# A change to a kernel

A Trainium2 kernel in Tile. Each change is traced through the code before it is run; then its result is given, and at the end why.

## The reference

~~~python
import numpy as np
import jax
import jax.numpy as jnp
def _softmax(x, axis=-1):
    return jax.nn.softmax(x, axis=axis)
def _gelu(x):
    return jax.nn.gelu(x, approximate=True)
def _silu(x):
    return jax.nn.silu(x)
def _sigmoid(x):
    return jax.nn.sigmoid(x)
def _layernorm(x, axis=-1, eps=1e-05):
    m = jnp.mean(x, axis=axis, keepdims=True)
    v = jnp.var(x, axis=axis, keepdims=True)
    return (x - m) / jnp.sqrt(v + eps)
def _scatter_add(tgt, idx, src, axis=0):
    return tgt.at[idx].add(src)
def _segment_sum(src, seg, n):
    return jax.ops.segment_sum(src, seg, n)
kernel_name = 'mk_gnn_preln_d1_gnn_r8_07dfc9'
def setup_inputs(seed: int=0):
    np.random.seed(seed)
    _w = jnp.asarray
    def _rec_inputs():
        import jax
        import jax.numpy as jnp
        _gk = jax.random.key(seed)
        x = -8.776e-05 + 1 * jax.random.normal(jax.random.fold_in(_gk, 1), (2500, 256), jnp.float32)
        src = jax.random.randint(jax.random.fold_in(_gk, 2), (80000,), 0, 2500, jnp.int32)
        dst = jax.random.randint(jax.random.fold_in(_gk, 3), (80000,), 0, 2500, jnp.int32)
        _o = jnp.argsort(dst, stable=True)
        src = src[_o]
        dst = dst[_o]
        return (x, src, dst)
    x, src, dst = _rec_inputs()
    def _L0_gnn_setup():
        import jax, jax.numpy as jnp
        import numpy as np
        N = 2500
        E = 40000
        DIN = 256
        DOUT = 256
        L = 3
        def _edge_conv(x, src, dst, W, b):
            xi = x[dst]
            xj = x[src]
            m = jnp.concatenate([xi, xj - xi], axis=-1) @ W + b
            s = jax.ops.segment_sum(m, dst, num_segments=N)
            cnt = jax.ops.segment_sum(jnp.ones((dst.shape[0],), m.dtype), dst, num_segments=N)
            return s / jnp.maximum(cnt, 1.0)[:, None]
        key = jax.random.key(seed)
        ks = jax.random.split(key, 4 + 2 * L)
        x = jax.random.normal(ks[0], (N, DIN), dtype=jnp.float32)
        edge_index = jax.random.randint(ks[1], (2, E), 0, N, dtype=jnp.int64)
        scale = 0.05
        inp = {'x': x, 'edge_index': edge_index}
        din = DIN
        for l in range(L):
            inp[f'W{l}'] = jax.random.normal(ks[2 + l], (2 * din, DOUT), dtype=jnp.float32) * scale
            inp[f'b{l}'] = jnp.zeros((DOUT,), dtype=jnp.float32)
            din = DOUT
        cat_dim = DIN + L * DOUT
        inp['Wf'] = jax.random.normal(ks[2 + L], (cat_dim, DOUT), dtype=jnp.float32) * scale
        inp['bf'] = jnp.zeros((DOUT,), dtype=jnp.float32)
        return inp
    _L0_gnn_all = _L0_gnn_setup()
    _L0_gnn_in = {k: v for k, v in _L0_gnn_all.items() if k in ('W0', 'b0', 'W1', 'b1', 'W2', 'b2', 'Wf', 'bf')}
    del _L0_gnn_all
    return {'x': x, 'src': src, 'dst': dst, 'L0_gnn_W0': _L0_gnn_in['W0'], 'L0_gnn_b0': _L0_gnn_in['b0'], 'L0_gnn_W1': _L0_gnn_in['W1'], 'L0_gnn_b1': _L0_gnn_in['b1'], 'L0_gnn_W2': _L0_gnn_in['W2'], 'L0_gnn_b2': _L0_gnn_in['b2'], 'L0_gnn_Wf': _L0_gnn_in['Wf'], 'L0_gnn_bf': _L0_gnn_in['bf']}
def reference(x, src, dst, L0_gnn_W0, L0_gnn_b0, L0_gnn_W1, L0_gnn_b1, L0_gnn_W2, L0_gnn_b2, L0_gnn_Wf, L0_gnn_bf):
    import jax
    import jax.numpy as jnp
    def _L0_gnn_ref(x, edge_index, W0, b0, W1, b1, W2, b2, Wf, bf):
        import jax, jax.numpy as jnp
        import numpy as np
        N = 2500
        E = 40000
        DIN = 256
        DOUT = 256
        L = 3
        def _edge_conv(x, src, dst, W, b):
            xi = x[dst]
            xj = x[src]
            m = jnp.concatenate([xi, xj - xi], axis=-1) @ W + b
            s = jax.ops.segment_sum(m, dst, num_segments=N)
            cnt = jax.ops.segment_sum(jnp.ones((dst.shape[0],), m.dtype), dst, num_segments=N)
            return s / jnp.maximum(cnt, 1.0)[:, None]
        src, dst = (edge_index[0], edge_index[1])
        xs = [x]
        h = x
        for W, b in ((W0, b0), (W1, b1), (W2, b2)):
            h = jax.nn.relu(_edge_conv(h, src, dst, W, b))
            xs.append(h)
        cat = jnp.concatenate(xs, axis=-1)
        return cat @ Wf + bf
    edge_index = jnp.stack([src, dst])
    h = jnp.maximum(_layernorm(x, axis=-1), 0.0)
    x = x + _L0_gnn_ref(h, edge_index, L0_gnn_W0, L0_gnn_b0, L0_gnn_W1, L0_gnn_b1, L0_gnn_W2, L0_gnn_b2, L0_gnn_Wf, L0_gnn_bf)
    return x
~~~

## The kernel

This version passes the check below. Parts that the changes do not touch are left out, as marked.

~~~python
from contextlib import ExitStack
import concourse.bass as bass
import concourse.tile as tile
from concourse import mybir
from concourse.masks import make_identity
from concourse._compat import with_exitstack
F32 = mybir.dt.float32
I32 = mybir.dt.int32
AF = mybir.ActivationFunctionType
OP = mybir.AluOpType
PSUM = bass.MemoryType.PSUM
DRAM = bass.MemoryType.DRAM
@with_exitstack
def general(ctx: ExitStack, tc: tile.TileContext, x, src, dst, Ws, bs, Wf, bf, out):
    nc = tc.nc
    P = 128
    N, D = x.shape
    E = src.shape[0]
    NT = (N + P - 1) // P
    NP = NT * P
    LAST = N - (NT - 1) * P
    L = len(Ws)
    DC = D // P
    NCH = E // P
    J = 5
    NB = NCH // J
    EB = J * P
    G = 512
    NG = NP // G
# ... lines 30 to 35 left out
    const = ctx.enter_context(tc.tile_pool(name="const", bufs=1))
    dram = ctx.enter_context(tc.tile_pool(name="dram", bufs=1, space=DRAM))
# ... lines 38 to 41 left out
    at = dram.tile([CELLS + EB, 1], F32, name="at")
    build = ctx.enter_context(ExitStack())
    bpool = build.enter_context(tc.tile_pool(name="build", bufs=1))
# ... lines 45 to 80 left out
    order = bpool.tile([P, EB], I32, name="order")
    nc.gpsimd.iota(order, pattern=[[1, EB]], base=0, channel_multiplier=-1)
# ... lines 83 to 128 left out
    hT = const.tile([P, DC, NP], F32, name="hT")
    def take(l, t):
        ht = h[l % 2][:, t, :]
        pt = ps_one.tile([P, DC, P], F32, name="pt")
        for c in range(DC):
            nc.tensor.transpose(pt[:, c, :], ht[:, c * P:(c + 1) * P], ident)
        nc.scalar.copy(hT[:, :, t * P:(t + 1) * P], pt)
        pf = ps_one.tile([P, D], F32, name="pf")
        for c in range(DC):
            nc.tensor.matmul(pf, hT[:, c, t * P:(t + 1) * P], wf_sb[:, l * DC + c, :],
                             start=(c == 0), stop=(c == DC - 1))
        nc.vector.tensor_add(acc[:, t, :], acc[:, t, :], pf)
        if l == L:
            n = P if t < NT - 1 else LAST
            nc.scalar.dma_start(out[t * P:t * P + n, :], acc[:n, t, :])
# ... lines 144 to 167 left out
    stream = ctx.enter_context(tc.tile_pool(name="stream", bufs=4))
# ... lines 169 to 226 left out
def run(it):
    for _ in it:
        pass
def weave(one, n_one, two, n_two):
    i = j = 0
    while one is not None or two is not None:
        if two is None or (one is not None and i * n_two <= j * n_one):
            if next(one, DONE) is DONE:
                one = None
            i += 1
        else:
            if next(two, DONE) is DONE:
                two = None
# ... lines 240 to 244 left out
def by_windows(ctx: ExitStack, tc: tile.TileContext, x, src, dst, Ws, bs, Wf, bf, out, missing):
    nc = tc.nc
    PE, DVE, ACT, POOL, SP = nc.tensor, nc.vector, nc.scalar, nc.gpsimd, nc.sync
    PEo, DVEo, POOLo, ACTo, SPo = (InOrder(tc, e) for e in (PE, DVE, POOL, ACT, SP))
    P = 128
    N, D = x.shape
    E = src.shape[0]
    NT = (N + P - 1) // P
    NP = NT * P
    LAST = N - (NT - 1) * P
    L = len(Ws)
    DC = D // P
    R = E // P
    W = 6
    CH = 2
    S = 8
    CAP = CH * P
    KEEP = 3
    FROM = KEEP - 1
# ... lines 264 to 270 left out
    NB = NT * W
    N0 = NT * KEEP
    N1 = NT * (W - FROM)
    BW = 4
    TURN = 2
    REP = 2
    AHEAD = 4
    GWS = []
    while sum(GWS) < NW:
        GWS.append(min(84, NW - sum(GWS)))
    G = max(GWS) * W
    GS = G
    NG = len(GWS)
    Q = NT // 2
    BY_TURNS = [k for b in range(0, NT, 5) for i in (0, 1) for k in range(b + i, b + 5, 2)]
    assert NT == 2 * Q
    PAD = 96
    assert W <= S - 2 and NT * S <= 256
# ... lines 289 to 292 left out
    assert E == P * R and N <= NV <= NP and BW * NB <= 512 and G <= 512 and CAP <= 256
    assert E + P < 2 ** 24 and LAST <= PAD < P - 1 and D == DC * P
    const = ctx.enter_context(tc.tile_pool(name="const", bufs=1))
    dram = ctx.enter_context(tc.tile_pool(name="wdram", bufs=1, space=DRAM))
    wpool = ctx.enter_context(tc.tile_pool(name="wpool", bufs=2))
    first_layer = ctx.enter_context(ExitStack())
    early = first_layer.enter_context(tc.tile_pool(name="early", bufs=1))
    hot = first_layer.enter_context(tc.tile_pool(name="hot", bufs=2))
    head = [ctx.enter_context(ExitStack()) for _ in range(2)]
    ps_z = head[0].enter_context(tc.tile_pool(name="ps_z", bufs=4, space=PSUM, side="right"))
    ps_t = head[1].enter_context(tc.tile_pool(name="ps_t", bufs=2, space=PSUM))
    ps = [head[1].enter_context(tc.tile_pool(name="ps_c", bufs=2, space=PSUM))]
    def bank():
        return ps[-1].tile([P, 512], F32, name="bank")
    acc = const.tile([P, NT, D], F32, name="acc")
    hT = const.tile([P, DC, NP], F32, name="hT")
    zh = const.tile([P, 2, Q * D + 32], F32R, name="zh")
    zl = const.tile([P, 2, Q * D + 32], F32R, name="zl")
    key_m = early.tile([P, NW + 1, CH, REP], BF16, name="key_m")
    key_n = early.tile([P, NW + 1, CH, REP], BF16, name="key_n")
# ... lines 313 to 319 left out
    iota_m = const.tile([P, P], BF16, name="iota_m")
    iota_n = const.tile([P, NB], BF16, name="iota_n")
    deg = const.tile([P, WG, W + 1], F32, name="deg")
    gsum = const.tile([P, WG, W + 5], F32, name="gsum")
    nc_ = const.tile([P, W + 2], F32, name="nc_")
    deg_b = const.tile([P, WG, W + 1], BF16, name="deg_b")
    below = const.tile([P, CH, WG], F32, name="below")
    back_b = const.tile([P, P + 1], BF16, name="back_b")
    const.tile([P, 16], F32, name="between")
# ... lines 329 to 335 stand in the diff
    pp = pre.enter_context(tc.tile_pool(name="pre", bufs=1))
    pw = pre.enter_context(tc.tile_pool(name="prework", bufs=2))
    shift = pp.tile([P, P + 1], F32, name="shift")
    ident = shift[:, :P]
    def tile_of(z, t):
        return z[:, t % 2, t // 2 * D:(t // 2 + 1) * D]
    def pair_of(z, q):
        return z[:, :, q * D:(q + 1) * D]
    dst_rows = dst.rearrange("(p c) -> p c", p=P)
# ... lines 345 to 353 left out
    load_x(SPo, *chunks[0])
    load_x(SPo, *chunks[1])
    ws = [None] * L
    wfs = [None] * (L + 1)
    raws = [None] * (L + 1)
    raw_pools = [pp]
    def new_raw(l):
        raws[l] = raw_pools[-1].tile([P, DC, 2, D], F32, name="wbf", bufs=1)
    def load_wb(l, queue=SP):
        if raws[l] is None:
            new_raw(l)
        ws[l] = (wts[l] if l == 1 else wpool.tile([P, DC, D], F32, name="wt")), raws[l][:, :, 0, :]
        queue.dma_start(ws[l][1], Ws[l][D:2 * D, :].rearrange("(c p) d -> p c d", p=P))
    wts = [None] * L
    def load_wt(l, queue=SP):
        queue.dma_start(wts[l] if l == 1 else ws[l][0], Ws[l][0:D, :].rearrange("(c p) d -> p c d", p=P))
    def load_wf(l, queue=SP):
        if l == L:
# ... lines 372 to 376 left out
    load_wf(0, SPo)
    load_x(SPo, *chunks[3])
    load_x(SPo, *chunks[4])
    load_wt(0, SPo)
    line_i = pp.tile([P, 1], I32, name="line_i")
    lim_i = pp.tile([P, WG], I32, name="lim_i")
    POOLo.iota(line_i[:, 0:1], pattern=[[0, 1]], base=W, channel_multiplier=W)
    POOLo.iota(lim_i[:, 1:], pattern=[[WB * W, WG - 1]], base=FIRST * W, channel_multiplier=W)
    limr_i = pp.tile([P, WG * P], I32, name="limr_i")
    POOLo.iota(limr_i.rearrange("p (i n) -> p i n", n=P), pattern=[[WB * W, WG], [W, P]], base=(FIRST - WB) * W, channel_multiplier=0)
    POOLo.iota(limr_i[:, :P], pattern=[[W, P]], base=W, channel_multiplier=0)
    POOLo.memset(limr_i[:, FIRST:FIRST + 1], 0)
    row_i = pp.tile([P, MORE], I32, name="row_i")
    POOLo.iota(row_i, pattern=[[0, MORE]], base=-P, channel_multiplier=1)
# ... lines 391 to 425 left out
        for _ in range(cold[0]):
# ... lines 427 to 430 left out
    after = pp.tile([P, 1], F32, name="after")
# ... lines 432 to 467 left out
        DVEo.tensor_scalar(behind, limr_i, after, None, op0=OP.is_gt)
        DVEo.scalar_tensor_tensor(pick, limr_i, first, behind, op0=OP.is_gt, op1=OP.subtract)
# ... lines 470 to 536 left out
    def key_copy(i, q):
        n0, n1 = 1 if i else 0, min(P if i else FIRST + 1, NW + 1 - BLOCKS[i])
        to = (key_m, key_n)[q]
# ... lines 540 to 544 left out
    def degrees(i):
# ... lines 546 to 554 left out
        for a0, b0, n in ((0, 0, W - FROM), (W - FROM, W, KEEP)):
            to, of = deg[:, i, a0:a0 + n], gsum[:, i, b0:b0 + n + 2]
# ... lines 557 to 565 left out
        for c0, c1 in ((0, 4), (4, W)):
            pc = bank()
            for c in range(c0, c1):
                to = pc[:, (c - c0) * P:(c - c0) * P + n]
# ... lines 570 to 587 left out
        DVEo.reduce_sum(found, fewer, axis=mybir.AxisListType.X)
# ... lines 589 to 609 left out
                sts[t] = pw.tile([P, 6], F32, name="st", bufs=3)
# ... lines 611 to 640 left out
    def product(q, w):
        to = pz[q, w is wfs[0]] = warmed(ps_z.tile([P, DC * D], F32, name="pz"))
# ... lines 643 to 671 left out
    def group_of(g):
        return sum(GWS[:g]) * W, GWS[g] * W
    def touched(g):
        c0, n = group_of(g)
# ... lines 676 to 678 left out
    windows = [(g, s, min(BW, GWS[g] - s)) for g in range(NG) for s in range(0, GWS[g], BW)]
    ones_of = {}
    def compare(b):
# ... lines 682 to 684 left out
        w0 = sum(GWS[:g]) + s
        two = b > 0 and b + 1 < len(windows) and windows[b + 1][0] == g
        nb += windows[b + 1][2] if two else 0
        one_m = hot.tile([P, 2 * BW * CH, P], BF16, name="one_m", bufs=2)
        one_n = hot.tile([P, 2 * BW * (N0 + N1)], BF16, name="one_n", bufs=2)
        one_n = one_n[:, :nb * (N0 + N1)].rearrange("p (w n) -> p w n", w=nb)
        for one, iota, keys_ in (
                (one_m[:, :nb * CH, :], iota_m,
                 key_m.rearrange("p w j r -> p (w j) r")[:, CH * w0 + 1:CH * (w0 + nb) + 1, :]),
                (one_n[:, :, :N1], iota_n[:, NB - N1:], key_n[:, w0 + 1:w0 + nb + 1, 0, :]),
                (one_n[:, :, N1:], iota_n[:, :N0], key_n[:, w0:w0 + nb, 1, :])):
            to = one.rearrange("p k (m r) -> p k m r", r=REP)
            DVEo.tensor_tensor(
                to, iota.rearrange("p (m r) -> p m r", r=REP).unsqueeze(1).to_broadcast(list(to.shape)),
                keys_.unsqueeze(2).to_broadcast(list(to.shape)), op=OP.is_equal)
        ones_of[b] = one_m, one_n, one_m
        if two:
            ones_of[b + 1] = one_m[:, BW * CH:, :], one_n[:, BW:, :], one_m
# ... lines 703 to 708 left out
    def counts(b):
        done.add(b)
        _, s, nb = windows[b]
        one_m, one_n, _ = ones_of[b]
        pb = counted[b] = bank()
        for w in range(nb):
            to = pb[:, w * NB:(w + 1) * NB]
            PEo.matmul(to[:, :N0], one_m[:, w * CH, :], one_n[:, w, N1:], start=True, stop=False, skip_group_check=True)
            PEo.matmul(to[:, NB - N1:], one_m[:, w * CH + 1, :], one_n[:, w, :N1], start=False, stop=True, skip_group_check=True)
    def take_counts(b, a):
        _, s, nb = windows[b]
        ACTo.copy(
            a[:, :, s * W:(s + nb) * W].rearrange("p t (w c) -> p t w c", c=W),
            counted.pop(b)[:, :nb * NB].rearrange("p (w c t) -> p t w c", w=nb, c=W))
    def build(g, a):
        bs = [b for b in range(len(windows)) if windows[b][0] == g]
        for i in range(0, len(bs), TURN):
            for b in bs[i:i + TURN]:
                counts(b)
            for b in bs[i:i + TURN]:
                take_counts(b, a)
            top_up()
# ... lines 731 to 741 stand in the diff
        yield
    def by_count(g):
# ... lines 744 to 750 stand in the diff
        c0, n = group_of(g)
        pa = [ps_left.tile([P, 512], F32, name="bank") for _ in range(DC)]
        ways = [(o, c) for c in range(DC) for o in range(DC)]
        units = [(0, k) for k in BY_TURNS]
        for i, u in enumerate(own):
            units.insert(u + i, (1, i))
        last = {}
        for kind, i in units:
            last.update({o: (kind, i, o) for o in (range(DC) if kind == 0 else ways[i][:1])})
        for kind, i in units:
            if kind == 0:
                for o in range(DC):
                    for z in (zh, zl):
                        unit[0] = PE.matmul(pa[o][:, :n], tile_of(z, i)[:, o * P:(o + 1) * P], a[:, i, :n],
                                            start=(i == 0 and z is zh),
                                            stop=(z is zl and last[o] == (kind, i, o)))
            else:
                o, c = ways[i]
                for k in range(3 if g else 0):
                    unit[0] = PE.matmul(pa[o][:, :n], own_forms[0].parts[k][:, c, o * P:(o + 1) * P], own_parts[c][k],
                                        start=False, stop=(k == 2 and last[o] == (kind, i, o)))
                if g == 0:
                    PE.matmul(pa[o][:, :n], ws[0][0][:, c, o * P:(o + 1) * P], hT[:, c, c0:c0 + n],
                              start=False, stop=(last[o] == (kind, i, o)))
                elif i == DC - 1:
                    split_own(g, 1)
            yield
        for o in range(DC):
            ACT.activation(hT[:, o, c0:c0 + n], pa[o][:, :n], AF.Relu)
    a = new_a(0)
    acts = {
        "lim": limits, "first": find_first, "next": find_next, "pick": find_rows,
        "dstr": lambda: ACTo.copy(dst_r[:, MORE:], dst_i),
# ... lines 784 to 788 left out
        "io": small_numbers, "dg": second_chunk, "ws": lambda: DVEo.tensor_sub(ws[0][0], ws[0][0], ws[0][1]),
        "st": stats, "sq": roots, "rc": scales, "of": offsets, "nP": lambda t: normalize(t, POOLo),
        "nD": lambda t: normalize(t, DVEo), "nA": lambda t: normalize(t, ACTo), "T": turn, "R": take_turned,
        "Z": lambda q: product(q, ws[0][1]), "V": lambda q: with_b(), "H": split_high, "L": split_low,
# ... lines 793 to 796 left out
    order = """
        lim io st0 dstr first sq0 warm12 next rc0 of0 pick nA1 nP0 warm3 T0 st2 R0 pk00 pk01 sg01 st1 F0 sq2
# ... lines 799 to 814 left out
    ps_left = banks_of.enter_context(tc.tile_pool(name="ps_left", bufs=4, space=PSUM))
# ... lines 816 to 820 left out
    apools.append(second.enter_context(tc.tile_pool(name="apool1", bufs=1)))
# ... lines 822 to 828 left out
    splits, coming = {}, []
    def block():
        return ready.tile([P, 2, 512], F32R, name="block")
# ... lines 832 to 845 left out
    class Forms:
        def __init__(self, raw, rest, parts=None):
# ... lines 848 to 851 left out
        def low(self):
            for c in range(DC):
                DVEo.scalar_tensor_tensor(self.rest[c], self.raw[:, c, :], C1, self.parts[0][:, c, :].bitcast(F32),
                                            op0=OP.mult, op1=OP.subtract)
        def across(self):
            for c in range(DC):
                ACTo.activation(self.parts[1][:, c, :], self.rest[c], AF.Copy, scale=E12)
# ... lines 859 to 861 left out
        def last(self):
            for c in range(DC):
                ACTo.activation(self.parts[2][:, c, :], self.rest[c], AF.Copy, scale=1.0 / C1)
    own_forms, own_parts = [], {}
    def forms_of_own():
        parts = [hot.tile([P, DC, D], F32R, name=f"own_w{k}", bufs=1) for k in range(3)]
        f = Forms(ws[0][0], [ws[0][0][:, c, :] for c in range(DC)], parts)
        own_forms.append(f)
        for step in f.high, f.low, f.across, f.last:
            step()
            yield
        split_own(1, 0)
    def split_own(g, c):
        c0, n = group_of(g)
        h = hT[:, c, c0:c0 + n]
        high, low, across = own_parts[c] = [hot.tile([P, GS], F32R, name=f"own_h{k}", bufs=1)[:, :n] for k in range(3)]
        ACTo.activation(high, h, AF.Copy, scale=DOWN)
        DVEo.tensor_sub(low, h, high.bitcast(F32))
        DVEo.scalar_tensor_tensor(across, low.bitcast(F32), -E12, high.bitcast(F32), op0=OP.mult, op1=OP.add)
    def split_in_blocks(q, whole=True):
        two = [block().rearrange("p c n -> p (c n)") for _ in range(2)]
        return Split(q, [two[0][:, :2 * D], two[0][:, 2 * D:], two[1][:, :2 * D]], whole)
    def first_forms():
        DVEo.tensor_sub(ws[1][0], ws[1][0], ws[1][1])
        yield
        coming.append(Forms(flat(1), [flat(1)[:, c, :] for c in range(DC)]))
        coming[0].high()
        coming[0].low()
        yield
        coming[0].across()
        coming[0].last()
        yield
        for q in range(2):
            split_in_blocks(q)
            yield
    def add_bf():
        for t in range(0, NT, 5):
            DVEo.tensor_add(acc[:, t:t + 5, :], acc[:, t:t + 5, :], bf_sb.unsqueeze(1).to_broadcast([P, 5, D]))
            yield
            yield
    def raw_of_next():
        raws[1] = hot.tile([P, 2 * BW * CH, P], BF16, name="one_m", bufs=2).rearrange("p k m -> p (k m)") \
# ... lines 904 to 909 stand in the diff
        own = [NT] * 4 if g == 0 else [3, 3, 8, 8]
        if g + 1 < NG:
            a1 = new_a(g + 1)
            one = build(g + 1, a1)
            left = -(-len([b for b in windows if b[0] == g + 1]) // TURN)
            units = NT + DC * DC
            at = {(i + 1) * (units - 4) // left - 1 for i in range(left)}
            if g == 0:
                at = {2 + i * 18 // (left - 1) for i in range(left)}
                next(extra), next(extra)
            if g:
# ... lines 921 to 926 stand in the diff
            ready = ctx.enter_context(tc.tile_pool(name="ready", bufs=7, side="right"))
            extra = chain(shares(), (None for _ in range(4)), first_forms())
        for u, _ in enumerate(layer(0, g, a, own, PEo, ACTo)):
# ... lines 930 to 935 stand in the diff
                by_count(0)
            if u == NT - 1 and g + 1 < NG:
                run(extra)
                by_count(g + 1)
                if g + 2 == NG:
                    raw_of_next()
# ... lines 942 to 959 stand in the diff
    sl = late.tile([P, 2, Q * D + 32], F32R, name="sl")
    wsum = late.tile([P, 4, P], F32, name="wsum")
    M3, S5, S2, M4 = range(4)
# ... lines 963 to 970 stand in the diff
        DVEo.tensor_add(to[:, M4, :], to[:, S2, :], x[:, 2, :])
    def sums_of(z, q):
        return z[:, q % 2, q // 2 * 2 * D:(q // 2 + 1) * 2 * D]
    def times(to, split, i, forms):
        for c in range(DC):
            for k in range(3):
                PEo.matmul(to, split.parts[k][:, c, i * P:(i + 1) * P], forms.parts[k][:, c, :],
                           start=(c == 0 and k == 0), stop=(c == DC - 1 and k == 2))
    def add_to_acc(t, po):
        DVEo.scalar_tensor_tensor(acc[:, t, :], po, share[:, t:t + 1], acc[:, t, :], op0=OP.mult, op1=OP.add)
    class Nodes:
        def __init__(self, l, q):
            self.l, self.q, self.two = l, q, (2 * q, 2 * q + 1)
        def multiply(self, split, forms):
            self.banks = [bank(), bank()]
            for i in range(2):
# ... lines 987 to 993 stand in the diff
                    DVEo.scalar_tensor_tensor(part, pz, share[:, t:t + 1], brow[:, self.l % 2, :],
                                              op0=OP.mult, op1=OP.add)
                else:
                    ACTo.activation(part, pz, AF.Copy, scale=share[:, t:t + 1])
            both = self.zf.rearrange("p (h d) -> p h d", h=2)
            ACTo.copy(pair_of(zh, q), both)
            DVEo.tensor_sub(pair_of(zl, q), both, pair_of(zh, q).bitcast(F32))
# ... lines 1001 to 1008 stand in the diff
    def part_of(what, z, j):
# ... lines 1010 to 1020 stand in the diff
                SPo.dma_start(st[:, i, :, :], a_dram[g][:, 4 * c:4 * c + 4, :])
            return st
        def make(self, c, what, st, made):
            to = made[what] = block()[:, :, :GS]
            b11, b21, b12, b22 = (st[:, g, h::2, :] for g in range(2) for h in range(2))
            if what[0] == "b":
                ACTo.copy(to, {"b11": b11, "b21": b21, "b22": b22}[what])
            elif what == "r1":
                DVEo.tensor_add(b12, b11, b12)
                ACTo.copy(to, b12)
            elif what == "r2":
                DVEo.tensor_add(b22, b12, b22)
                ACTo.copy(to, b22)
            elif what == "r3":
# ... lines 1035 to 1127 stand in the diff
            for c in range(5):
                loads.append((p, c))
                made = {}
                for part, what in SEVEN:
                    steps.append((len(loads) - 1, p, c, part, what, made))
        return steps, loads
    class Stream:
        def __init__(self, l):
            self.l = l
            self.steps, self.loads = steps_of(l)
            self.loaded, self.n = [], 0
        def load(self, upto):
            while len(self.loaded) < min(upto, len(self.loads)):
                p, c = self.loads[len(self.loaded)]
                self.loaded.append(p.load(c))
# ... lines 1143 to 1156 stand in the diff
                p.multiply(c, part, what, made)
                if c == Q // 2 - 1:
# ... lines 1159 to 1164 stand in the diff
    def split(q):
        tile_ = stage.tile([P, 4 * GS], F32R, name="staged")
        Split(q, [tile_[:, k * 2 * D:(k + 1) * 2 * D] for k in range(3)])
    begun, bias = [], add_bf()
    for l in range(1, L):
# ... lines 1170 to 1204 stand in the diff
            load_wb(l + 1, SPo)
            load_wt(l + 1, SPo)
        load_wf(l + 1, SPo)
        after = orders[l + 1]
# ... lines 1209 to 1222 stand in the diff
                raw = flat(l + 1)
                coming[:] = [Forms(raw, [raw[:, c, :] if l + 1 < L else raws[L][:, c, 0, :] for c in range(DC)])]
                coming[0].high()
                coming[0].low()
            if n == 66:
# ... lines 1228 to 1238 stand in the diff
                    PEo.matmul(po[k], hT[:, c, (2 * q + k) * P:(2 * q + k + 1) * P], wfs[L][:, c, :],
                               start=(c == 0), stop=(c == DC - 1))
            else:
                times(po[k], splits[q], k, coming[0])
        for k in range(2):
            t = 2 * q + k
            add_to_acc(t, po[k])
            n = P if t < NT - 1 else LAST
            if i < Q - 4 and q < Q - 1:
                if k:
                    d = SPo.dma_start(out[(t - 1) * P:(t + 1) * P, :].rearrange("(k p) d -> p k d", p=P),
                                      acc[:, t - 1:t + 1, :])
            else:
                d = (ACTo if i >= Q - 4 and k else SPo).dma_start(out[t * P:t * P + n, :], acc[:n, t, :])
            if i == Q - 2:
# ... lines 1254 to 1256 left out
        elif i == 1:
            split_in_blocks(3)
        elif i < 4:
            split((5, 4)[i - 2])
    return near_end
def gnn_kernel(tc: tile.TileContext, x, src, dst, Ws, bs, Wf, bf, out):
    nc = tc.nc
    with tc.tile_pool(name="flag", bufs=1) as flag:
# ... lines 1265 to 1278 left out
def kernel(**inputs):
# ... lines 1280 to 1290 left out
    shape = tuple(inputs["x"].shape)
# ... lines 1292 to 1298 left out
~~~

## The check

Each version is built for the chip and then run in the instruction-level simulator with its race detector on. The run must end, and the outputs must be finite and agree with the reference within bounds. A version can fail by a data race, a semaphore race, a deadlock, NaN or inf, wrong values, a read of memory that it has not written, or a refusal by the build. The simulator fills memory that was never written with NaN and refuses most reads of bytes that still belong to an earlier tile. Tile gives a tile its slot at its first write; tiles of one tag take their slots in the order in which the code first writes them, while other ready work may be reordered; a deadlock over slots is found when the kernel is built.

## Change 1, to the kernel above

~~~diff
--- before.py
+++ after.py
@@ -329,7 +329,10 @@
     pairs = [(0, 1), (2, 3)]
     alone = NG - 1
     assert NG == 5
-    a_dram = [dram.tile([P, NT, GS], BF16, name=f"a_dram{g}") for g in range(NG)]
+    a_dram = [dram.tile([P, NT, GS], BF16, name=f"a_dram{g}") for g in range(alone)]
+    H = (GWS[alone] * W + 3) // 4 * 2
+    SECOND = slice(GWS[alone] * W - H, GWS[alone] * W)
+    lone_dram = dram.tile([P, Q, 7, H], F32, name="lone_dram")
     src_e, dst_e = (dram.tile([E + P, 1], I32, name=f"{z}_e") for z in ("src", "dst"))
     apools = [first_layer.enter_context(tc.tile_pool(name="apool0", bufs=1))]
     pre = ctx.enter_context(ExitStack())
@@ -731,11 +734,15 @@
             yield
     def finish(g, a):
         c0, n = group_of(g)
-        if n < GS:
-            DVEo.memset(a[:, :, n:].bitcast(F32), 0.0)
         ACTo.copy(a[PAD:PAD + 1, NT - 1, :n], cnt[PAD:PAD + 1, c0:c0 + n])
-        for t in range(0, NT, 5):
-            POOLo.dma_start(a_dram[g][:, t:t + 5, :], a[:, t:t + 5, :].bitcast(F32))
+        if g == alone:
+            halves = a.bitcast(F32).rearrange("p (q h) n -> p q h n", h=2)
+            for h in range(2):
+                ACTo.dma_start(lone_dram[:, :, h, :], halves[:, :, h, :H])
+            ACTo.dma_start(lone_dram[:, :, 2, :], halves[:, :, 1, SECOND])
+        else:
+            for t in range(0, NT, 5):
+                POOLo.dma_start(a_dram[g][:, t:t + 5, :], a[:, t:t + 5, :].bitcast(F32))
         if g == 0:
             for t in range(0, NT, 5):
                 add_x(t, t + 5)
@@ -744,7 +751,7 @@
         c0, n = group_of(g)
         for o in range(DC):
             DVEo.tensor_mul(hT[:, o, c0:c0 + n], hT[:, o, c0:c0 + n], cnt[:, c0:c0 + n])
-        if g > 1:
+        if 1 < g < alone:
             split_own(g, 0)
     unit = [None]
     def layer(l, g, a, own, PE=PE, ACT=ACT):
@@ -904,6 +911,28 @@
             .bitcast(F32).rearrange("p (c t d) -> p c t d", c=DC, t=2)
         load_wb(1, SPo)
         load_wf(1, SPo)
+    def sums_of_alone(a):
+        def in_two(t, n):
+            return t[:, :2 * n * H].bitcast(F32R).rearrange("p (k n) -> p k n", k=n)
+        one_m = hot.tile([P, 2 * BW * CH, P], BF16, name="one_m", bufs=2).rearrange("p k m -> p (k m)")
+        one_n = [hot.tile([P, 2 * BW * (N0 + N1)], BF16, name="one_n", bufs=2) for _ in range(2)]
+        places = [[in_two(one_m, 4)], [in_two(t, 2) for t in one_n]]
+        for q in range(Q):
+            if q == KEPT:
+                places += [[lone_sums.tile([P, 4, H], F32R, name="lone_r")] for _ in range(2)]
+            place = places[q % 2 if q < KEPT else q % 4]
+            r = [t[:, k, :] for t in place for k in range(t.shape[1])]
+            one, two = a[:, 2 * q:2 * q + 2, :H].bitcast(F32), a[:, 2 * q:2 * q + 2, SECOND].bitcast(F32)
+            DVEo.tensor_add(r[0], one[:, 0, :], two[:, 0, :])
+            DVEo.tensor_add(r[1], r[0].bitcast(F32), two[:, 1, :])
+            DVEo.tensor_sub(r[2], one[:, 0, :], r[1].bitcast(F32))
+            DVEo.tensor_add(r[3], r[1].bitcast(F32), one[:, 1, :])
+            k = 3
+            for t in place:
+                SPo.dma_start(lone_dram[:, q, k:k + t.shape[1], :], t.bitcast(F32))
+                k += t.shape[1]
+            yield
+    KEPT = 4
     extra = chain(degrees(0), finish(0, a), later_loads(), degrees(1))
     for g in range(NG):
         at = {}
@@ -921,6 +950,8 @@
                 own = [sorted(at)[j] + 1 for j in ((5, 6, 9, 10) if g == 1 else (2, 3, 7, 8))]
         else:
             second.close()
+            third = ctx.enter_context(ExitStack())
+            lone_sums = third.enter_context(tc.tile_pool(name="lone_sums", bufs=2))
             raw_pools.append(ctx.enter_context(tc.tile_pool(name="raw", bufs=1, side="right")))
             bf_sb = raw_pools[-1].tile([P, D], F32, name="bf_sb")
             SPo.dma_start(bf_sb, bass.AP(tensor=bf.tensor, offset=bf.offset, ap=[[0, P], [1, D]]))
@@ -930,6 +961,8 @@
             if u in at:
                 next(one)
             next(extra, None)
+            if g == alone and u % 2:
+                next(seven, None)
             if g == 0 and u > NT // 2 and u % 2:
                 next(extra, None)
             if g == 0 and u == NT // 2 + 1:
@@ -942,18 +975,26 @@
         run(extra)
         if g + 1 < NG:
             run(finish(g + 1, a1))
+            if g + 1 == alone:
+                seven = sums_of_alone(a1)
+                for _ in range(KEPT - 1):
+                    next(seven)
+                split_own(alone, 0)
+                next(seven)
             a = a1
         extra = chain(() if g else forms_of_own(), degrees(g + 2) if g + 2 < WG else ())
+    run(seven)
+    third.close()
     first_layer.close()
     turn_of = [0, 0]
     def next_bank(i, n):
         turn_of[i] += 1
         return (ps_right if (turn_of[i] - 1) % n < 4 else ps_left).tile([P, 512], F32, name="bank")
-    def bank():
-        return next_bank(0, 6)
+    def bank(n=4):
+        return next_bank(0, n)
     def any_bank():
         return next_bank(1, 8)
-    tmps = ctx.enter_context(tc.tile_pool(name="tmps", bufs=6))
+    tmps = ctx.enter_context(tc.tile_pool(name="tmps", bufs=3))
     stage = ctx.enter_context(tc.tile_pool(name="stage", bufs=4))
     late = ctx.enter_context(tc.tile_pool(name="late", bufs=1))
     sh = late.tile([P, 2, Q * D + 32], F32R, name="sh")
@@ -963,8 +1004,14 @@
     SEVEN = (("x", 0, 0), "b11"), (("x", 0, 1), "b21"), (("s", M4), "b22"), (("s", S5), "r1"), \
         (("s", S2), "r2"), (("s", M3), "r3"), (("x", 1, 1), "r4")
     LEAD = 5
+    halves = []
+    def two_tmps():
+        return tmps.tile([P, 8, P], F32, name="tmp")
     def tmp():
-        return tmps.tile([P, 512], F32, name="tmp")
+        if not halves:
+            t = two_tmps().rearrange("p k n -> p (k n)")
+            halves.extend((t[:, :512], t[:, 512:]))
+        return halves.pop(0)[:, :GS]
     def combine(to, x):
         DVEo.tensor_sub(to[:, M3:S5 + 1, :], x[:, 1::2, :], x[:, 0:2, :])
         DVEo.tensor_sub(to[:, S2, :], to[:, M3, :], x[:, 3, :])
@@ -987,7 +1034,8 @@
                 times(self.banks[i], split, i, forms)
         def parts(self):
             q = self.q
-            self.zf = tmp()
+            self.both = two_tmps()
+            self.zf, self.raw = (self.both[:, k:k + 4, :].rearrange("p k n -> p (k n)") for k in (0, 4))
             for i, t in enumerate(self.two):
                 part, pz = self.zf[:, i * D:(i + 1) * D], self.banks[i][:, :D]
                 if t == NT - 1:
@@ -1001,8 +1049,7 @@
             for i, t in enumerate(self.two):
                 add_to_acc(t, self.banks[i][:, D:])
         def combine(self):
-            self.raw = tmp()
-            combine(self.raw.rearrange("p (s n) -> p s n", s=4), self.zf.rearrange("p (s n) -> p s n", s=4))
+            combine(self.both[:, 4:8, :], self.both[:, 0:4, :])
         def sums(self):
             ACTo.copy(sums_of(sh, self.q), self.raw)
             DVEo.tensor_sub(sums_of(sl, self.q), self.raw, sums_of(sh, self.q).bitcast(F32))
@@ -1010,11 +1057,55 @@
         if what[0] == "x":
             return tile_of((zh, zl)[z], 2 * j + what[2])[:, what[1] * P:(what[1] + 1) * P]
         return sums_of((sh, sl)[z], j)[:, what[1] * P:(what[1] + 1) * P]
-    class Pair:
+    class Sevens:
+        def own_sum(self, i):
+            one, two, r = self.one, self.two, self.r
+            if i == 0:
+                r["r1"] = self.temp()
+                DVEo.tensor_add(r["r1"], hT[:, 0, one], hT[:, 0, two])
+            elif i == 1:
+                r["r2"] = self.temp()
+                DVEo.tensor_add(r["r2"], r["r1"], hT[:, 1, two])
+            elif i == 2:
+                r["r3"] = self.temp()
+                DVEo.tensor_sub(r["r3"], hT[:, 0, one], r["r2"])
+            elif i == 3:
+                r["r4"] = self.temp()
+                DVEo.tensor_add(r["r4"], r["r2"], hT[:, 1, one])
+        def own_factors(self, part, what):
+            one, two = self.one, self.two
+            w = ws[self.l][0][:, part[2], part[1] * P:(part[1] + 1) * P] if part[0] == "x" else wsum[:, part[1], :]
+            m = {"b11": hT[:, 0, one], "b21": hT[:, 1, one], "b22": hT[:, 1, two]}.get(what)
+            return w, self.r[what] if m is None else m
+        def take(self, what):
+            m, one, two = self.bank.pop(what), self.one, self.two
+            if what == "b11":
+                self.e1 = self.temp()
+                ACTo.copy(self.e1, m)
+            elif what == "b21":
+                DVEo.tensor_add(hT[:, 0, one], m, self.e1)
+            elif what == "b22":
+                self.f = self.temp()
+                DVEo.tensor_sub(self.f, self.e1, m)
+            elif what == "r1":
+                self.e5, self.v = self.r["r1"], self.r["r2"]
+                ACTo.copy(self.e5, m)
+                DVEo.tensor_add(self.f, m, self.f)
+            elif what == "r2":
+                DVEo.tensor_add(self.v, m, self.e1)
+                DVEo.tensor_add(hT[:, 0, two], m, self.f)
+            elif what == "r3":
+                DVEo.tensor_add(self.v, m, self.v)
+                DVEo.tensor_add(hT[:, 1, two], self.v, self.e5)
+                ACTo.activation(hT[:, :, two], hT[:, :, two], AF.Relu, scale=-1.0)
+            else:
+                DVEo.tensor_add(hT[:, 1, one], m, self.v)
+                ACTo.activation(hT[:, :, one], hT[:, :, one], AF.Relu)
+    class Pair(Sevens):
         def __init__(self, l, i):
             self.l, self.i = l, i
             self.one, self.two = (slice(c0, c0 + n) for c0, n in map(group_of, pairs[i]))
-            self.bank, self.r = {}, {}
+            self.bank, self.r, self.temp = {}, {}, tmp
         def load(self, c):
             st = stage.tile([P, 8 * GS], BF16, name="staged").rearrange("p (g t n) -> p g t n", g=2, n=GS)
             for i, g in enumerate(pairs[self.i]):
@@ -1035,93 +1126,48 @@
                 DVEo.tensor_sub(to, b11, b22)
             else:
                 DVEo.tensor_add(to, b22, b21)
-        def own_sum(self, i):
-            one, two, r = self.one, self.two, self.r
-            if i == 0:
-                r["r1"] = tmp()[:, :GS]
-                DVEo.tensor_add(r["r1"], hT[:, 0, one], hT[:, 0, two])
-            elif i == 1:
-                r["r2"] = tmp()[:, :GS]
-                DVEo.tensor_add(r["r2"], r["r1"], hT[:, 1, two])
-            elif i == 2:
-                r["r3"] = tmp()[:, :GS]
-                DVEo.tensor_sub(r["r3"], hT[:, 0, one], r["r2"])
-            elif i == 3:
-                r["r4"] = tmp()[:, :GS]
-                DVEo.tensor_add(r["r4"], r["r2"], hT[:, 1, one])
         def multiply(self, c, part, what, made):
             if c == 0:
                 self.bank[what] = any_bank()[:, :GS]
             to = self.bank[what]
             if c == Q // 2 - 1:
-                if part[0] == "x":
-                    w = ws[self.l][0][:, part[2], part[1] * P:(part[1] + 1) * P]
-                else:
-                    w = wsum[:, part[1], :]
-                m = {"b11": hT[:, 0, self.one], "b21": hT[:, 1, self.one], "b22": hT[:, 1, self.two]}.get(what)
-                PEo.matmul(to, w, self.r[what] if m is None else m, start=False, stop=False)
+                w, m = self.own_factors(part, what)
+                PEo.matmul(to, w, m, start=False, stop=False)
             for k, j in enumerate((2 * c, 2 * c + 1)):
                 for z in range(2):
                     unit[0] = PEo.matmul(to, part_of(part, z, j), made[what][:, k, :],
                                          start=(c == 0 and k == 0 and z == 0),
                                          stop=(c == Q // 2 - 1 and k == 1 and z == 1))
-        def take(self, what):
-            m, one, two = self.bank.pop(what), self.one, self.two
-            if what == "b11":
-                self.e1 = tmp()[:, :GS]
-                ACTo.copy(self.e1, m)
-            elif what == "b21":
-                DVEo.tensor_add(hT[:, 0, one], m, self.e1)
-            elif what == "b22":
-                self.f = tmp()[:, :GS]
-                DVEo.tensor_sub(self.f, self.e1, m)
-            elif what == "r1":
-                self.e5 = tmp()[:, :GS]
-                ACTo.copy(self.e5, m)
-                DVEo.tensor_add(self.f, m, self.f)
-            elif what == "r2":
-                self.v = tmp()[:, :GS]
-                DVEo.tensor_add(self.v, m, self.e1)
-                DVEo.tensor_add(hT[:, 0, two], m, self.f)
-            elif what == "r3":
-                DVEo.tensor_add(self.v, m, self.v)
-                DVEo.tensor_add(hT[:, 1, two], self.v, self.e5)
-                ACTo.activation(hT[:, :, two], hT[:, :, two], AF.Relu, scale=-1.0)
-            else:
-                DVEo.tensor_add(hT[:, 1, one], m, self.v)
-                ACTo.activation(hT[:, :, one], hT[:, :, one], AF.Relu)
-    class Alone:
+    class Alone(Sevens):
         def __init__(self, l, order):
             self.l, self.order = l, order
-            self.c0, self.n = group_of(alone)
-            self.to = [ps_left.tile([P, 512], F32, name="bank")[:, :self.n] for _ in range(DC)]
-            self.blocks = {}
-        def make(self, p):
-            q = self.order[p]
-            to = self.blocks[p] = block()
-            ACTo.copy(to[:, :, :GS], loaded[p // 2][:, q % 2 * 2:q % 2 * 2 + 2, :])
+            c0, n = group_of(alone)
+            self.one, self.two = slice(c0, c0 + H), slice(c0 + n - H, c0 + n)
+            banks = [ps_left.tile([P, 512], F32, name="bank") for _ in range(4)]
+            self.bank = {what: banks[k // 2][:, k % 2 * 256:k % 2 * 256 + H] for k, (_, what) in enumerate(SEVEN)}
+            self.blocks, self.r, self.free = {}, {}, []
+        def temp(self):
+            if not self.free:
+                t = two_tmps()
+                self.free = [t[:, 2 * k:2 * k + 2, :].rearrange("p k n -> p (k n)")[:, :H] for k in range(4)]
+            return self.free.pop(0)
+        def load(self, p):
+            st = stage.tile([P, 4 * GS], F32R, name="staged")[:, :7 * H].rearrange("p (k n) -> p k n", k=7)
+            SPo.dma_start(st.bitcast(F32), lone_dram[:, self.order[p], :, :])
+            self.blocks[p] = st
+        def own(self, i, j):
+            for k, (part, what) in list(enumerate(SEVEN))[i:j]:
+                PEo.matmul(self.bank[what], *self.own_factors(part, what), start=(k % 2 == 0), stop=False,
+                           skip_group_check=True)
         def multiply(self, p):
-            block = self.blocks.pop(p)
-            for i in range(2):
-                t = 2 * self.order[p] + i
-                for o in range(DC):
-                    for z in (zh, zl):
-                        unit[0] = PEo.matmul(self.to[o], tile_of(z, t)[:, o * P:(o + 1) * P], block[:, i, :self.n],
-                                             start=False, stop=False)
-        def own(self, o, c):
-            PEo.matmul(self.to[o], ws[self.l][0][:, c, o * P:(o + 1) * P],
-                       hT[:, c, self.c0:self.c0 + self.n], start=(c == 0), stop=(c == DC - 1))
+            st = self.blocks.pop(p)
+            for k, (part, what) in enumerate(SEVEN):
+                for z in range(2):
+                    unit[0] = PEo.matmul(self.bank[what], part_of(part, z, self.order[p]), st[:, k, :], start=False,
+                                         stop=(p == Q - 1 and z == 1), skip_group_check=True)
         def end(self):
-            for o in range(DC):
-                self.own(o, 1)
-            for o in range(DC):
-                ACTo.activation(hT[:, o, self.c0:self.c0 + self.n], self.to[o], AF.Relu)
-    loaded = {}
-    def load_alone(k, order):
-        c = order[2 * k] // 2
-        st = stage.tile([P, 8 * GS], BF16, name="staged").rearrange("p (t n) -> p t n", n=GS)[:, :4, :]
-        SPo.dma_start(st, a_dram[alone][:, 4 * c:4 * c + 4, :])
-        loaded[k] = st
+            for _, what in SEVEN:
+                self.take(what)
     def steps_of(l):
         steps, loads = [], []
         for p in Pair(l, 0), Pair(l, 1):
@@ -1143,14 +1189,16 @@
         def make(self, upto):
             while self.n < min(upto, len(self.steps)):
                 m, p, c, part, what, made = self.steps[self.n]
-                if what == "r2":
+                if what == "r2" and m:
                     next(bias, None)
                 p.make(c, what, self.loaded[m], made)
                 self.n += 1
                 if self.n == len(self.steps) or self.steps[self.n][0] != m:
                     self.load(m + 4)
-        def run(self, tick):
+        def run(self, tick, held):
             for n, (m, p, c, part, what, made) in enumerate(self.steps):
+                if n == HOLD:
+                    held()
                 self.make(n + LEAD + 1)
                 if c == 2:
                     p.own_sum([w for _, w in SEVEN].index(what) - 2)
@@ -1159,6 +1207,7 @@
                     p.take(what)
                 tick(n)
     AHEAD_H = 2
+    HOLD = 3
     PLAIN = (2, 7)
     LAG = 2
     orders = [None, list(range(Q)), [8, 9, 0, 1, 2, 3, 7, 6, 5, 4], [8, 9, 0, 1, 2, 3, 7, 6, 5, 4]]
@@ -1170,35 +1219,37 @@
         order = orders[l]
         lone = Alone(l, order)
         if l == 1:
-            load_alone(0, order)
             split(order[2])
         pending = []
         stream = Stream(l)
-        for i in range(Q + LAG):
-            if 0 < i <= Q:
-                lone.make(i - 1)
+        combine(wsum, ws[l][0].rearrange("p c (o n) -> p (c o) n", o=2))
+        for k in range(4):
+            lone.own_sum(k)
+        for i in range(Q + LAG - 1):
+            if pending:
+                pending.pop(0).sums()
             if i < Q:
-                q = order[i]
-                n = Nodes(l, q)
-                n.multiply(splits.pop(q), coming[0])
-                if i + AHEAD_H < Q and i % 2 == 1:
-                    load_alone((i + 1) // 2, order)
+                n = Nodes(l, order[i])
+                n.multiply(splits.pop(order[i]), coming[0])
                 n.parts()
                 n.combine()
-                if i + AHEAD_H < Q and order[i + AHEAD_H] not in splits:
-                    split(order[i + AHEAD_H])
                 pending.append(n)
-            if i and pending:
-                pending.pop(0).sums()
-            if 0 < i <= DC:
-                lone.own(i - 1, 0)
+            if i < 2:
+                lone.own(3 * i, 3 + 4 * i)
             if i >= LAG:
                 lone.multiply(i - LAG)
-            if i == Q - 1:
-                load_alone(Q // 2 - 1, order)
-                stream.load(3)
-        stream.make(2)
-        lone.end()
+            if i < Q:
+                lone.load(i)
+            if i + AHEAD_H < Q and order[i + AHEAD_H] not in splits:
+                split(order[i + AHEAD_H])
+            if i >= Q - AHEAD_H:
+                stream.load(i - Q + AHEAD_H + 1)
+        stream.make(3)
+        def held():
+            lone.multiply(Q - 1)
+            stream.load(4)
+            stream.make(5)
+            lone.end()
         turn_of[1] = 0
         if l + 1 < L:
             load_b(l + 1, SPo)
@@ -1209,14 +1260,10 @@
         def tick(n):
             if n == 68 and l + 1 == L:
                 begun.append(split_in_blocks(6, False))
-            if n == 3:
-                combine(wsum, ws[l][0].rearrange("p c (o n) -> p (c o) n", o=2))
             if n == 40 and l + 1 < L:
                 DVEo.tensor_sub(ws[l + 1][0], ws[l + 1][0], ws[l + 1][1])
             if n in (49, 56):
                 split(after[(n - 49) // 7])
-            if n == 63 and l + 1 < L:
-                load_alone(0, after)
             if n in ((65,) if l + 1 < L else (63, 65)):
                 split(after[2 + (65 - n) // 2])
             if n == 64:
@@ -1228,11 +1275,12 @@
                 coming[0].across()
             if n == 67:
                 coming[0].last()
-        stream.run(tick)
+        stream.run(tick, held)
     order = orders[L]
+    turn_of[0] = 0
     for i, q in enumerate(order):
-        po = bank()
-        po = [po[:, :D], bank()[:, :D] if i == Q - 1 else po[:, D:]]
+        po = bank(6)
+        po = [po[:, :D], bank(6)[:, :D] if i == Q - 1 else po[:, D:]]
         for k in range(2):
             if q in PLAIN:
                 for c in range(DC):
~~~

### Trace

1. The diff in order.
 - `a_dram` shrinks to groups 0–3. `H`, `SECOND` and `lone_dram` [P, Q, 7, H] F32 are new.
 - `finish` drops the tail memset, and the last group goes to `lone_dram` by three ACT DMAs.
 - `split_own(alone, 0)` moves.
 - `sums_of_alone` uses tags `one_m` and `one_n` and a new pool `lone_sums`.
 - `bank()` now takes 4 turns, and `tmps` becomes 3 slots of twice the size.
 - `Nodes` holds one tile, `both`. `Sevens` is shared by `Pair` and `Alone`.
 - `Alone` works on four `ps_left` banks with two products in each.
 - The layer loop, `held`, the `wsum` timing and `turn_of[0]` are rearranged.

2. Sizes. N=2500, W=6 and four groups of 84 windows give 504 columns each. With NW=417 (the least that covers N) the last group has 81 windows, so n=486. H=(486+3)//4*2=244 and `SECOND`=242:486, so the halves share columns 242 and 243. With n=504, H=252 and there is no overlap.

3. Does the overlap spoil in-place results? `take("b21")` writes `hT[:, 0, one]`, and "r2" then overwrites 242–243 with the negated value. `AF.Relu, scale=-1.0` on `two` finishes them, and the later Relu on `one` leaves a non-negative value unchanged. In half 1, "r4" overwrites 242–243 with `one`'s own result before its Relu. All own factors are read at i=0 and 1, long before `end`. The values hold.

4. Removed memset. Only the last group had n<GS. `layer` reads `a[:, i, :n]`, and the new readers stop at column n. Nothing reads the tail.

5. Algebra. `Pair.make` forms r1=b11+b12, r2=r1+b22, r3=b11-r2, r4=r2+b21, with g as the half and h as the tile parity. `sums_of_alone` forms one0+two0, +two1, one0-that, +one1: the same. The DRAM places 0,1,2 are one0, one1, two1 and 3..6 are r1..r4, which is the order of `SEVEN`. The PAD row is copied into `a` before both readers.

6. `hot` views. `one_m` holds 2048 bf16 and the view needs 2·4·244=1952. `one_n` holds 8·140=1120 and needs 976. Both also fit at H=252 (2016 and 1008).
 Slots: `raw_of_next` takes one `one_m` slot at u=19 of layer 3, the sums take the other, and the compare tiles have had their last reader in `build`. Both `one_n` slots go to the sums.
 From q=4 the places are q%4, with two `lone_sums` tiles. `lone_sums` is bound in the g==alone branch before the fifth `next(seven)`. Twelve odd units drive the six remaining steps.

7. `split_own(alone, 0)` now follows `finish`. `by_count(4)` ran at u=19, and the first reader is unit 3 of layer 4. The `own_h` slot of group 3 is free, since that layer's products are all issued.

8. Pool closing. `a` of group 4 is in `apool0`, which `first_layer` holds, so it is not in the pool closed there. `third.close()` precedes `first_layer.close()`, which is stack order. `lone_sums` adds 2·4·244·4=7808 bytes per partition, where `second` frees 20·504·4=40320; the right side takes 28672 for `ready`, plus `raw`. The remaining pools are partly left out, so the total cannot be formed. The late pools keep their bytes (tmps 3·4096=6·2048).

9. PSUM groups. `own` starts with `k % 2 == 0`: k=0 clears bank 0, and k=1 writes columns 256.. with clear bits and so overwrites. The same holds for 2/3 and 4/5, with 6 alone. The Trainium skill's PSUM page allows exactly this: only the first matmul issued in the bank has `first_mm`, and the groups use disjoint columns. `own` covers all seven by i=1, before the first `multiply` at i=2.

10. Bank supply. The lone product holds all four `ps_left` slots. `bank()` with n=4 always picks `ps_right`. `any_bank` turns 0–3 are right, and turn 4 (step n=4) is left. `held` at n=3 issues `multiply(9)` and `end` before it, so the banks are released by earlier instructions. `turn_of[0] = 0` and `bank(6)` come after both layers.

11. `tmps`, three slots. Lone r1..r4 share tile A through the loop. At trip i, `sums()` of i-1 precedes the new `both`, so at most A plus two are live. `end` takes tile B for e1 and f. The stream's first temp is at c==2 (n=16), after `end`. A pair uses r1 r2 | r3 r4 | e1 f, three tiles, with v and e5 reusing r2 and r1. Pair 1 starts after pair 0's takes. Slots come from a free pool, so holding A does not block rotation.

12. `stage`, four slots, l=1. At i=1 live: split 2, load 0, load 1, split 3. At i=2, `multiply` frees split 2 and load 0, then load 2 and split 4: four. At i=8: load 7, split 9, load 8, m0. At i=9: load 8, load 9, m0, m1. At i=10, m2 replaces load 8.
 Question: does m3 need load 9's slot before `held`? At n=1 `make(7)` completes m0's seven steps and calls `load(4)`, so m3 takes m0's slot. `held`'s own `load(4)` and `make(5)` then do nothing. For l=2, three earlier splits plus load 0 also stay within four.

13. `ready`, seven slots: at n=2 the eighth block waits for step 0's product, which precedes it and needs a right bank already drained. No cycle. `Alone` no longer takes blocks.

14. Operands and order. `lone.load` DMAs F32 to an F32 view on SP, so no cast arises. `lone_dram` is written by ACT and SP and read later through a Tile DRAM tile, so semaphores follow. `multiply(p)` at i=p+2 follows `sums` at i=p+1, and p=9 follows i=10. F32R tiles filled through `st.bitcast(F32)` hold small integers. Whether the builder objects to that is not stated by the Trainium skill.

15. `wsum` is combined before the loop. Its earlier readers in the previous layer are tracked, and `ws[l][0]` is already differenced (`first_forms`, or n==40).

16. No fault was found. The riskiest new access is two products in one bank, closed by `start=(k % 2 == 0)` with disjoint columns. The residue is the uncountable space around `lone_sums` and the F32R loads. The forecast is a pass.

Verdict before the run: it passes the check (chance of passing: 75 in 100).

### Result

The version passed the check. It also gave the right result on a Trainium2 chip.

## Why change 1 passed

A near version gave wrong values:

~~~text
output 0 (2500, 256): relative error 4.556e-01 (under 2e-2 is asked for); farthest at (2494, 140): 5.5300679206848145 for -0.5170589685440063
~~~

From that version to this one (the hunks that bear on the fault; 14 others are left out):

~~~diff
--- before.py
+++ after.py
@@ -1034,7 +1050,5 @@
                 add_to_acc(t, self.banks[i][:, D:])
         def combine(self):
-            x, to = self.both[:, 0:4, :], self.both[:, 4:8, :]
-            DVEo.tensor_sub(to[:, M3:S5 + 1, :], x[:, 1::2, :], x[:, 0:2, :])
-            DVEo.tensor_sub(to[:, S2:M4 + 1, :], to[:, M3:M3 + 1, :].to_broadcast([P, 2, P]), self.both[:, 3:6:2, :])
+            combine(self.both[:, 4:8, :], self.both[:, 0:4, :])
         def sums(self):
             ACTo.copy(sums_of(sh, self.q), self.raw)
@@ -1144,6 +1157,7 @@
             self.blocks[p] = st
         def own(self, i, j):
-            for part, what in SEVEN[i:j]:
-                PEo.matmul(self.bank[what], *self.own_factors(part, what), start=True, stop=False, skip_group_check=True)
+            for k, (part, what) in list(enumerate(SEVEN))[i:j]:
+                PEo.matmul(self.bank[what], *self.own_factors(part, what), start=(k % 2 == 0), stop=False,
+                           skip_group_check=True)
         def multiply(self, p):
             st = self.blocks.pop(p)
~~~

The riskiest place is `Alone`: two products share one PSUM bank, `banks[k // 2][:, k % 2 * 256:k % 2 * 256 + H]`. The Trainium skill's PSUM page gives the rule: a first matmul with the start flag clears the written-bits of the whole bank in its quadrants, and the next matmul without it overwrites where a bit is clear. `start=(k % 2 == 0)` clears once per bank; the odd product finds its bits clear and overwrites, on disjoint columns.

The near version had `start=True` for every product in `own`. The start of product 1 cleared product 0's bits, so the next `multiply` replaced product 0's own term instead of adding to it. Products 2 and 4 suffer likewise.

The near version also had a second fault. Its `combine` took M4 as M3 minus `self.both[:, 3:6:2, :]`, whose second slice is S5, giving 2·x1 - x0 - x3. The shared `combine` gives S2 + x2 = x1 - x0 - x3 + x2, which the `two` half needs.

Both faults yield finite wrong values. Row 2494 lies in the last group's second half, which both reach. The message does not separate them; each alone was not run.

The trace in hindsight. The forecast was right. Step 9 decided it, with the start flag on even products only. Step 5 checked the r sums but not the node-side M4; the passing version is safe there because `Nodes.combine` calls the shared `combine`. One detail is off: step 1 puts two products in each of the four banks, but with seven products the fourth bank holds only one, as step 9 says. The pass settles the doubts left open in steps 8, 14 and 16: the space fits, and these F32R tiles, which a DMA fills from `lone_dram` through an F32 view, are accepted. Step 2's 417 windows rested on a left-out definition of `NW`, and step 8's total could not be formed.

To carry over. When a change packs two accumulation groups that are open at the same time into one PSUM bank and quadrant, check that at most the first matmul issued there carries the start flag. When a seven-product scheme's operand sums are rewritten, expand each sum in the original blocks.
